# A change to a kernel

A Trainium2 kernel in raw Bass. Each change is traced through the code before it is run; then its result is given, and at the end why.

## The inputs

From the reference program:

~~~python
kernel_name = 'mk_hybrid_d1_jaxref_r8_07c625'
~~~

The reference program's inputs, by name, type and shape:

~~~text
L0_attn_a_x: float32 [16, 256, 128]
L0_attn_a_wq: float32 [128, 128]
L0_attn_a_wk: float32 [128, 128]
L0_attn_a_wv: float32 [128, 128]
L0_attn_b_w_q: float32 [16, 64, 128]
L0_attn_b_w_k: float32 [16, 64, 128]
L0_attn_b_w_v: float32 [16, 64, 128]
L0_attn_b_w_o: float32 [1024, 128]
L0_ffn_W1: float32 [8, 128, 512]
L0_ffn_b1: float32 [8, 512]
L0_ffn_W2: float32 [8, 512, 128]
L0_ffn_b2: float32 [8, 128]
L0_ffn_Wr: float32 [128, 8]
L0_ffn_br: float32 [8]
~~~

## The kernel

This version passes the check below. Parts that the changes do not touch are left out, as marked.

~~~python
from contextlib import ExitStack
import numpy as np
import concourse.bass as bass
from concourse import mybir
F32 = mybir.dt.float32
F32R = mybir.dt.float32r
BF16 = mybir.dt.bfloat16
I32 = mybir.dt.int32
ALU = mybir.AluOpType
ACT = mybir.ActivationFunctionType
AX = mybir.AxisListType
P = 128
NB, M, D = 16, 256, 128
TPB = M // P
NT = NB * TPB
H, DK = 16, 64
NPAIR = H // 2
E, F = 8, 512
FC = F // P
GROUPS = 2
GB = NB // GROUPS
GT = GB * TPB
NJ = GT + E - 1
NL = GROUPS * NJ
W1W = F + FC
W2W = FC * D + D
RING = 4
EPS = 1e-5
SCALE_A = float(1.0 / np.sqrt(np.float32(D)))
SCALE_B = float(1.0 / np.sqrt(np.float32(DK)))
MASKED, HIGHEST = -3.0e38, 3.4e38
YCHUNKS = ((0, 6), (6, 12), (12, 18), (18, NJ))
XCHUNKS = ((0, 4), (4, NJ))
C_ID, C_UP, C_ONE = 0, P, 2 * P
C_ZERO, C_MASK = 3 * P, 4 * P
C_E8 = 5 * P
C_SCAN = C_E8 + E
C_TILE = C_SCAN + E * GT
C_W = C_TILE + NJ * E
def one_pass(ap):
    return ap.bitcast(F32R)
def ds(i, n=1):
    return bass.ds(i, n)
def fixed(v):
    return isinstance(v, int)
def wait(eng, sem, value):
    if not fixed(value) or value > 0:
        eng.wait_ge(sem, value)
def turns(eng, body, first, last, n=2):
    assert first % n == 0 and last % n == 0
    with eng.Fori(first // n, last // n) as turn:
        for u in range(n):
            body(turn * n + u, u)
def peeled(body, first, last, n=2):
    for s in range(first, last):
        body(s, s % n)
def head_at(h):
    return h ^ 1
def expert_steps(eng, step):
    second = NJ // RING * RING
    peeled(step, 0, 2 * RING, RING)
    turns(eng, step, 2 * RING, second, RING)
    peeled(step, second, second + RING, RING)
    turns(eng, step, second + RING, NL // RING * RING, RING)
    peeled(step, NL // RING * RING, NL + 5, RING)
def has(b, n=NB):
    return not fixed(b) or 0 <= b < n
def build(nc, x, wqk_a, wv_a, rope, w_q, w_k, wv_b, w_o, W1, b1t, W2, b2, Wr, br, cst, out):
    ctx = ExitStack()
    with ctx:
        def sb(name, shape, dt=F32):
            return ctx.enter_context(nc.sbuf_tensor(name, shape, dt))
        def sem(name):
            return ctx.enter_context(nc.semaphore(name))
        xs_dram = [nc.dram_tensor(f"xs_dram{g}", [P * NJ, D], F32, kind="Internal").ap() for g in range(GROUPS)]
        ys_dram = [nc.dram_tensor(f"ys_dram{g}", [P * NJ, D], F32, kind="Internal").ap() for g in range(GROUPS)]
        X = sb("X", [P, NT, D])
        CST = sb("CST", [P, C_W])
# ... lines 79 to 82 left out
        WQK = sb("WQK", [P, 4, D])
        WVA = sb("WVA", [P, D])
        ROPE = sb("ROPE", [P, 2, 2 * M])
        QKh, QKl = (sb(n, [P, H, D]) for n in ("QKh", "QKl"))
        WVBh, WVBl = (sb(n, [P, H * DK]) for n in ("WVBh", "WVBl"))
        WO = sb("WO", [P, NPAIR, D])
        W1S = sb("W1S", [P, E, W1W])
        W2S = sb("W2S", [P, E, W2W])
        WRS = sb("WRS", [P, E])
        BRS = sb("BRS", [P, E])
        LN = {}
        for n in "AFB":
            LN[n] = {
                "stats": sb(f"stats{n}", [P, 2, TPB, 6]), "mv": sb(f"mv{n}", [P, 2, TPB, 2]),
                "var": sb(f"var{n}", [P, 2, TPB]), "rstd": sb(f"rstd{n}", [P, 2, TPB]),
                "out": LN["A"]["out"] if n == "B" else sb(f"ln{n}", [P, 2, TPB, D]),
                "s_stats": sem(f"ln{n}_stats"), "s_mv": sem(f"ln{n}_mv"), "s_var": sem(f"ln{n}_var"),
                "s_rstd": sem(f"ln{n}_rstd"), "s_out": sem(f"ln{n}_out"),
            }
        TOK = sb("TOK", [P, NT, D])
        XY = sb("XY", [P, NL, D])
# ... lines 104 to 114 left out
        xh, xl = (sb(n, [P, 2, M]) for n in ("xh", "xl"))
        g0 = lent[:, 2 * H * DK:2 * H * DK + 2 * P].rearrange("p (a q) -> p a q", a=2)
        gh, gl = (sb(n, [P, 2, P]) for n in ("gh", "gl"))
        nbb, rsb, rib = (sb(n, [P, 4, TPB]) for n in ("nbb", "rsb", "rib"))
        pb = sb("pb", [P, 4, 3 * P])
        pTh, pTl = (sb(n, [P, 2, M]) for n in ("pTh", "pTl"))
        pT1 = lent[:, 2 * H * DK + 2 * P:2 * H * DK + 4 * P].rearrange("p (a q) -> p a q", a=2)
        vh, vl = (sb(n, [P, 2, H * DK]) for n in ("vh", "vl"))
        v1 = lent[:, 0:2 * H * DK].rearrange("p (a c) -> p a c", a=2)
        yT = sb("yT", [P, 2, NPAIR, M])
        WQB = yT[0:DK, 0, :, :].rearrange("p a (c d) -> p (a c) d", c=2)
        WKB = yT[0:DK, 1, :, :].rearrange("p a (c d) -> p (a c) d", c=2)
        WVB = pb.rearrange("p a b -> p (a b)")[:, 0:H * DK]
        yflat = yT.rearrange("p a b m -> p (a b m)")
        w2b2 = yflat[:, 0:RING * W2W].rearrange("p (r w) -> p r w", r=RING)
        hT = yflat[:, RING * W2W:RING * W2W + 2 * F].rearrange("p (a c t) -> p a c t", a=2, c=FC)
        fT = sb("fT", [P, 2, M])
        LG = sb("LG", [P, NT, E])
        GATE = sb("GATE", [P, NT])
        POS = sb("POS", [P, NT], I32)
        TE = sb("TE", [P, NL], I32)
# ... lines 136 to 157 left out
        PS = ctx.enter_context(nc.psum_tensor("PS", [P, 8, 512], F32))
# ... lines 159 to 162 left out
        (a_xT_ps, a_xT, a_qk_ps, a_qks, a_sin, a_rot, a_rope, a_v_ps, a_v, a_scores, a_max, a_nb, a_exp, a_rinv, a_pT_ps, a_pT,
         a_out_ps, a_x) = (sem("a_" + n) for n in (
             "xT_ps", "xT", "qk_ps", "qks", "sin", "rot", "rope", "v_ps", "v", "scores", "max", "nb", "exp", "rinv", "pT_ps", "pT",
             "out_ps", "x"))
        r_xT_ps, r_xT, r_tok, r_lg_ps, r_lg = (sem("r_" + n) for n in ("xT_ps", "xT", "tok", "lg_ps", "lg"))
        r_step, r_exp, r_pre_ps = (sem("r_" + n) for n in ("step", "exp", "pre_ps"))
        scattered = [sem(f"scattered{k}") for k in range(4)]
# ... lines 170 to 175 left out
        b_qk_ps, b_qk, b_qkl, b_wv = (sem(n) for n in ("b_qk_ps", "b_qk", "b_qkl", "b_wv"))
        b_comb, b_xT_ps, b_xT, b_xl, b_v_ps, b_v, b_vl, b_out_ps, b_x = (
            sem("b_" + n) for n in ("comb", "xT_ps", "xT", "xl", "v_ps", "v", "vl", "out_ps", "x"))
        b_g_ps, b_g, b_gl, b_s_ps, b_nb, b_exp, b_rinv, b_p, b_pT_ps, b_pTh, b_pT, b_av, b_y = (
            sem("b_h" + n) for n in ("g_ps", "g", "gl", "s_ps", "nb", "exp", "rinv", "p", "pT_ps", "pTh", "pT", "av", "y"))
# ... lines 181 to 230 left out
        def _(pool):
            nc.gpsimd.memset(XY[:, 0:NJ, :], 0.0).then_inc(s_zero, 1)
            pool.wait_ge(s_castb, 1)
            def rstd(ln, n, slot):
                pool.wait_ge(ln["s_var"], n + 1)
                nc.gpsimd.tensor_tensor(ln["rstd"][:, slot, :], ln["var"][:, slot, :], half[:, :],
                                        ALU.pow).then_inc(ln["s_rstd"], 1)
            def scatter(k, t):
                tile = GT * (k % GROUPS) + t
                nc.gpsimd.indirect_dma_start(
                    out=xs_dram[k % GROUPS], out_offset=bass.IndirectOffsetOnAxis(ap=POS[:, tile:tile + 1], axis=0),
                    in_=TOK[:, tile, :], in_offset=None).then_inc(scattered[k], 16)
            def before_scatters(k):
                pool.wait_ge(r_step, STEPS * (k + 1))
                pool.wait_ge(r_tok, GB * (k + 1))
                if k < GROUPS:
                    pool.wait_ge(s_xs0, 32)
                else:
                    for c in range(len(XCHUNKS)):
                        pool.wait_ge(xs_in[k - GROUPS][c], 16)
            def gather(k, t):
                tile = GT * (k % GROUPS) + t
                nc.gpsimd.indirect_dma_start(
                    out=TOK[:, tile, :], out_offset=None, in_=ys_dram[k % GROUPS],
                    in_offset=bass.IndirectOffsetOnAxis(ap=POS[:, tile:tile + 1], axis=0)
                ).then_inc(gathered[k] if k < 3 else last_gathered[t // 4], 16)
            def attn_a(s, u):
                if has(s):
                    rstd(LN["A"], s, u)
                if has(s - 4):
                    rstd(LN["F"], s - 4, u)
                b = s - 1
                if has(b):
                    pool.wait_ge(a_qks, b + 1)
                    wait(pool, a_rope, b)
                    if fixed(b) and b == 0:
                        pool.wait_ge(s_wa, 48)
                    nc.gpsimd.tensor_tensor(rot[:, 1, :], qks[:, :], ROPE[:, 1, :], ALU.mult).then_inc(a_sin, 1)
# ... lines 269 to 282 left out
            def attn_b(s, u, more=None):
                hb, fb = s - 1, s - 2
                for h in range(H):
                    b, hh = (hb, h - 2) if h >= 2 else (fb, h - 2 + H)
                    if has(b):
                        pool.wait_ge(b_rinv, b * H + (hh + 1))
                        pool.sem_inc(pool_waited)
                        nc.gpsimd.tensor_scalar(pb[:, hh % 4, 0:P], pb[:, hh % 4, 0:P], rib[:, hh % 4, 0:1], 1.0,
                                                ALU.mult, ALU.mult)
                        nc.gpsimd.tensor_scalar(pb[:, hh % 4, P:3 * P], pb[:, hh % 4, P:3 * P], rib[:, hh % 4, 1:2],
                                                1.0, ALU.mult, ALU.mult).then_inc(b_p, 1)
                    if h == 11 and has(fb):
                        rstd(LN["F"], fb + NB, u)
                    if h == 6 and has(s):
                        rstd(LN["B"], s, u)
                    if more is not None:
                        more(h)
            def gather1(h):
                if h == 0:
                    pool.wait_ge(ys_out[1], 16 * len(YCHUNKS))
                gather(1, h)
            def scatter2(h):
                if h == 0:
                    before_scatters(2)
                scatter(2, h)
# ... lines 308 to 323 left out
        def _(act):
            def router_copies(n, tile, slot, bank):
                act.wait_ge(LN["F"]["s_out"], n + 1)
                nc.scalar.copy(TOK[:, ds(tile, TPB), :], LN["F"]["out"][:, slot, :, :]).then_inc(r_tok, 1)
                act.wait_ge(r_xT_ps, n + 1)
                wait(act, r_lg_ps, n - 1)
                nc.scalar.copy(fT[:, slot, :], PS[:, bank, 0:M]).then_inc(r_xT, 1)
            def attn_a(s, u):
                v = (u + 1) % 2
                b = s - 1
                if has(b):
                    act.wait_ge(a_xT_ps, b + 1)
                    wait(act, a_v_ps, b - 1)
                    nc.scalar.copy(xnT[:, v, :], PS[:, 4, 0:M]).then_inc(a_xT, 1)
                b = s - 5
                if has(b):
                    router_copies(b, TPB * b, v, 7)
                b = s - 3
                if has(b):
                    act.wait_ge(a_pT_ps, b + 1)
                    wait(act, a_out_ps, b - 1)
                    nc.scalar.copy(pTa[:, v, :, :], PS[:, 3, :].rearrange("p (t m) -> p t m", t=TPB)).then_inc(a_pT, 1)
                b = s - 1
                if has(b):
                    act.wait_ge(a_qk_ps, b + 1)
                    wait(act, a_sin, b)
                    nc.scalar.copy(qks[:, :], PS[:, 1, :]).then_inc(a_qks, 1)
                b = s - 2
                if has(b):
# ... lines 353 to 361 left out
                if has(b):
                    act.wait_ge(a_v_ps, b + 1)
                    wait(act, a_out_ps, b - 1)
                    nc.scalar.copy(va[:, v, :, :], PS[:, 5, 0:TPB * D].rearrange("p (t d) -> p t d", t=TPB)).then_inc(a_v, 1)
            def route(k):
                act.wait_ge(r_step, STEPS * k + SHIFT_STEP)
                nc.scalar.activation(r_ex[:, :, :], r_sh[:, :, :], ACT.Exp).then_inc(r_exp, 1)
            def experts(layer):
                n0 = NL * layer
                def ring(j):
                    return n0 if fixed(j) and j < 2 else n0 + (j - 1)
                def step(s, u):
                    w, v = u % 2, (u + 1) % 2
                    j = s - 2
                    if has(j, NL):
                        act.wait_ge(f_xT_ps, n0 + (j + 1))
                        wait(act, f_h_ps, ring(j))
                        nc.scalar.copy(xsT[:, w, :], PS[:, 2 + w, 0:P]).then_inc(f_xT, 1)
                    j = s - 3
                    if has(j, NL):
                        act.wait_ge(f_h_ps, n0 + (j + 1))
                        wait(act, f_y_ps, ring(j))
                        for c in range(FC):
                            last = nc.scalar.activation(hT[:, v, c, :], PS[:, v, c * P:(c + 1) * P], ACT.Gelu,
                                                        bias=w1b1[:, v, F + c:F + c + 1])
                        last.then_inc(f_gelu, 1)
                expert_steps(act, step)
            def attn_b(s, u):
                hb, fb, v = s - 1, s - 2, (u + 1) % 2
                for h in range(H):
                    if has(hb):
                        cnt = hb * H + h
                        act.wait_ge(b_g_ps, cnt + 1)
                        wait(act, b_s_ps, cnt - 1)
                        nc.scalar.copy(one_pass(gh[:, h % 2, :]), PS[:, 4 + h % 2, P:M])
                        nc.scalar.copy(g0[:, h % 2, :], PS[:, 4 + h % 2, 0:P]).then_inc(b_g, 1)
                        if h < 4:
                            act.wait_ge(b_v_ps, hb * 4 + (h + 1))
                            if h == 0:
                                wait(act, b_av, (hb - 1) * H)
                            to = (one_pass(vh[:, v, :]), v1[:, v, :])[h % 2]
                            nc.scalar.copy(to[:, (h // 2) * 512:(h // 2) * 512 + 512], PS[:, 6, :]).then_inc(b_v, 1)
                    b, hh = (hb, h - 3) if h >= 3 else (fb, h - 3 + H)
                    if has(b):
                        cnt = b * H + hh
                        act.wait_ge(b_pT_ps, cnt + 1)
                        wait(act, b_av, cnt - 1)
                        nc.scalar.copy(one_pass(pTh[:, hh % 2, :]), PS[:, 2 + hh % 2, 0:M]).then_inc(b_pTh, 1)
                    b, hh = (hb, h - 1) if h >= 1 else (fb, H - 1)
                    if has(b):
                        cnt = b * H + hh
                        act.wait_ge(b_nb, cnt + 1)
                        wait(act, b_pT_ps, cnt - 3)
                        wait(act, b_rinv, cnt - 3)
                        r = hh % 4
                        nc.scalar.activation(pb[:, r, 0:P], PS[:, hh % 2, 0:P], ACT.Exp, bias=nbb[:, r, 0:1],
                                             scale=-1.0, accum_out=rsb[:, r, 0:1])
                        nc.scalar.activation(pb[:, r, P:3 * P], PS[:, hh % 2, P:3 * P], ACT.Exp, bias=nbb[:, r, 1:2],
                                             scale=-1.0, accum_out=rsb[:, r, 1:2]).then_inc(b_exp, 1)
                    if h == 10 and has(s):
                        act.wait_ge(b_xT_ps, s + 1)
                        wait(act, b_s_ps, (s - 1) * H)
                        nc.scalar.copy(one_pass(xh[:, u, :]), PS[:, 6, 0:M])
                        nc.scalar.copy(xnT[:, u, :], PS[:, 6, 0:M]).then_inc(b_xT, 1)
                    if h == 13 and has(fb):
                        router_copies(fb + NB, TPB * fb, u, 6)
            peeled(attn_a, 0, 8)
            turns(act, attn_a, 8, 14)
            route(0)
            turns(act, attn_a, 14, 16)
            peeled(attn_a, 16, NB + 5)
            route(1)
            for q in range(4):
                act.wait_ge(b_qk_ps, q + 1)
                nc.scalar.copy(one_pass(QKh[:, 4 * q:4 * q + 4, :]),
                               PS[:, q, :].rearrange("p (h d) -> p h d", h=4)).then_inc(b_qk, 1)
            act.wait_ge(s_wb, 64)
            nc.scalar.copy(one_pass(WVBh[:, :]), WVB).then_inc(b_wv, 1)
            experts(0)
            peeled(attn_b, 0, 1)
# ... lines 442 to 450 left out
        def _(dve):
# ... lines 452 to 454 left out
            nc.vector.memset(half[:, :], -0.5).then_inc(s_castb, 1)
            def bn_stats(ln, n, tile, slot):
                dve.sem_inc(dve_waited)
                for i in range(TPB):
                    last = nc.vector.bn_stats(ln["stats"][:, slot, i, :], X[:, ds(tile + i), :])
                last.then_inc(ln["s_stats"], 1)
            def bn_aggr(ln, n, slot):
                dve.wait_ge(ln["s_stats"], n + 1)
                dve.sem_inc(dve_waited)
                for i in range(TPB):
                    last = nc.vector.bn_aggr(ln["mv"][:, slot, i, :], ln["stats"][:, slot, i, :])
                last.then_inc(ln["s_mv"], 1)
            def norm_var(ln, n, slot):
                dve.wait_ge(ln["s_mv"], n + 1)
                nc.vector.tensor_scalar(ln["var"][:, slot, :], ln["mv"][:, slot, :, 1], EPS, None,
                                        ALU.add).then_inc(ln["s_var"], 1)
            def norm_stats(ln, n, tile, slot):
                bn_stats(ln, n, tile, slot)
                bn_aggr(ln, n, slot)
                norm_var(ln, n, slot)
            def norm_apply(ln, n, tile, slot):
                dve.wait_ge(ln["s_rstd"], n + 1)
                for i in range(TPB):
                    last = nc.vector.tensor_scalar(ln["out"][:, slot, i, :], X[:, ds(tile + i), :],
                                                   ln["mv"][:, slot, i, 0:1], ln["rstd"][:, slot, i:i + 1],
                                                   ALU.subtract, ALU.mult)
                last.then_inc(ln["s_out"], 1)
            def logits(n, tile, bank):
                dve.wait_ge(r_lg_ps, n + 1)
                nc.vector.tensor_tensor(LG[:, ds(tile, TPB), :],
                                        PS[:, bank, M:M + TPB * E].rearrange("p (t e) -> p t e", t=TPB),
                                        BRS[:, None, :].to_broadcast([P, TPB, E]), ALU.add).then_inc(r_lg, 1)
            def attn_a(s, u):
                v = (u + 1) % 2
# ... lines 489 to 545 left out
            def route(k):
# ... lines 547 to 550 left out
                def then(ins):
                    done[0] += 1
                    ins.then_inc(r_step, 1)
                    dve.wait_ge(r_step, done[0])
                def over_e(ap):
                    return ap.unsqueeze(2).to_broadcast([P, GT, E])
                dve.wait_ge(r_lg, GB * (k + 1))
                then(nc.vector.reduce_max(r_mx[:, :], lg, AX.X))
                then(nc.vector.tensor_tensor(r_sh[:, :, :], lg, over_e(r_mx[:, :]), ALU.subtract))
# ... lines 560 to 570 left out
                dve.wait_ge(r_pre_ps, k + 1)
                then(nc.vector.tensor_copy(r_ps[:, :], PS[:, 7 if k < GROUPS else 6, 0:2 * E * GT]))
                assert done[0] == STEPS * k + READ_STEP
                pre = r_ps[:, 0:E * GT].rearrange("p (e t) -> p e t", e=E)
# ... lines 575 to 604 left out
            def experts(layer):
                n0 = NL * layer
                def ring(j):
                    return n0 if fixed(j) and j < 2 else n0 + (j - 1)
                def step(s, u):
                    v, w, r = (u + 1) % 2, u % 2, u % RING
# ... lines 611 to 619 left out
                    if has(j, NL):
# ... lines 621 to 627 left out
                        nc.vector.tensor_copy(w1b1[:, w, :], W1S[:, ds(e), :])
                        wait(dve, f_y, n0 if fixed(j) and j < RING else n0 + (j - (RING - 1)))
                        nc.vector.tensor_copy(w2b2[:, (u - 2) % RING, :], W2S[:, ds(e), :]).then_inc(f_w, 1)
                    j = s
                    if has(j, NL):
                        for kk in range(GROUPS):
                            for c, (j0, _) in enumerate(XCHUNKS):
                                if fixed(j) and j == (kk * NJ if kk else j0):
                                    dve.wait_ge(xs_in[GROUPS * layer + kk][c], 16)
                        wait(dve, f_xT_ps, ring(j))
                        nc.vector.tensor_copy(xs1[:, w, :], XY[:, ds(j), :]).then_inc(f_in, 1)
                expert_steps(dve, step)
            def combine(tile, s_inc):
                for i in range(TPB):
                    last = nc.vector.scalar_tensor_tensor(
                        out=X[:, ds(tile + i), :], in0=TOK[:, ds(tile + i), :], scalar=GATE[:, ds(tile + i)],
                        in1=X[:, ds(tile + i), :], op0=ALU.mult, op1=ALU.add)
                if s_inc is not None:
                    last.then_inc(s_inc, 1)
            def attn_b(s, u):
                hb, fb, v = s - 1, s - 2, (u + 1) % 2
                for h in range(H):
                    if h % 2 == 0:
                        b, hh = (hb, h - 5) if h >= 5 else (fb, h - 5 + H)
                        if has(b):
                            pair = hh // 2
                            dve.wait_ge(b_av, b * H + (hh + 1))
                            if pair == 0:
                                wait(dve, b_out_ps, b - 1)
                            nc.vector.tensor_copy(yT[:, v if b is hb else u, pair, :],
                                                  PS[:, 7, 0:M]).then_inc(b_y, 1)
                    b, hh = (hb, h - 2) if h >= 2 else (fb, h - 2 + H)
                    if has(b):
                        cnt = b * H + hh
                        dve.wait_ge(b_exp, cnt + 1)
                        wait(dve, b_p, cnt - 3)
                        nc.vector.reciprocal(rib[:, hh % 4, :], rsb[:, hh % 4, :]).then_inc(b_rinv, 1)
                    b, hh = (hb, h - 1) if h >= 1 else (fb, H - 1)
                    if has(b):
                        cnt = b * H + hh
                        dve.wait_ge(b_s_ps, cnt + 1)
                        dve.sem_inc(dve_waited)
                        for c0, c1, m in ((0, P, C_MASK), (P, 3 * P, C_ZERO)):
                            ps = PS[:, hh % 2, c0:c1]
                            last = nc.vector.tensor_tensor_reduce(
                                ps, ps, CST[:, m:m + c1 - c0], -SCALE_B, HIGHEST, ALU.add, ALU.min,
                                nbb[:, hh % 4, c0 // P:c0 // P + 1])
                        last.then_inc(b_nb, 1)
                    if has(hb):
                        dve.wait_ge(b_g, hb * H + (h + 1))
                        nc.vector.tensor_tensor(one_pass(gl[:, h % 2, :]), PS[:, 4 + h % 2, P:M], gh[:, h % 2, :],
                                                ALU.subtract).then_inc(b_gl, 1)
                    b, hh = (hb, h - 3) if h >= 3 else (fb, h - 3 + H)
                    if has(b):
                        cnt = b * H + hh
                        dve.wait_ge(b_pTh, cnt + 1)
                        nc.vector.tensor_tensor(one_pass(pTl[:, hh % 2, :]), PS[:, 2 + hh % 2, 0:M], pTh[:, hh % 2, :],
                                                ALU.subtract)
                        nc.vector.tensor_copy(pT1[:, hh % 2, :], PS[:, 2 + hh % 2, M:3 * P]).then_inc(b_pT, 1)
                    if h in (0, 2) and has(hb):
                        dve.wait_ge(b_v, hb * 4 + (h + 1))
                        c = slice(h // 2 * 512, h // 2 * 512 + 512)
                        nc.vector.tensor_tensor(one_pass(vl[:, v, c]), PS[:, 6, :], vh[:, v, c],
                                                ALU.subtract).then_inc(b_vl, 1)
                    if h == 8 and has(fb):
                        dve.wait_ge(b_out_ps, fb + 1)
                        nc.vector.tensor_tensor(X[:, ds(TPB * fb, TPB), :],
                                                PS[:, 6, 0:TPB * D].rearrange("p (t d) -> p t d", t=TPB),
                                                X[:, ds(TPB * fb, TPB), :], ALU.add).then_inc(b_x, 1)
                    if h == 9 and has(fb):
                        dve.wait_ge(b_x, fb + 1)
                        dve.wait_ge(r_tok, fb + (NB - 1))
                        bn_stats(LN["F"], fb + NB, TPB * fb, u)
                    if h == 10 and has(fb):
                        bn_aggr(LN["F"], fb + NB, u)
                    if h == 11 and has(fb):
                        norm_var(LN["F"], fb + NB, u)
                    if h == 12 and has(fb):
                        norm_apply(LN["F"], fb + NB, TPB * fb, u)
                    if h == 15 and has(fb):
                        logits(fb + NB, TPB * fb, 6)
                    if h == 3 and has(s):
                        if fixed(s) and s in (0, GB):
                            dve.wait_ge(gathered[s // GB], 16 * GT)
                        combine(TPB * s, b_comb)
                    if h == 4 and has(s):
                        dve.wait_ge(b_comb, s + 1)
                        wait(dve, b_xT_ps, s - 1)
                        bn_stats(LN["B"], s, TPB * s, u)
                    if h == 5 and has(s):
                        bn_aggr(LN["B"], s, u)
                    if h == 6 and has(s):
                        norm_var(LN["B"], s, u)
                    if h == 8 and has(s):
                        norm_apply(LN["B"], s, TPB * s, u)
                    if h == 11 and has(s):
                        dve.wait_ge(b_xT, s + 1)
                        nc.vector.tensor_tensor(one_pass(xl[:, u, :]), PS[:, 6, 0:M], xh[:, u, :],
                                                ALU.subtract).then_inc(b_xl, 1)
            peeled(attn_a, 0, 8)
            turns(dve, attn_a, 8, 14)
            route(0)
            turns(dve, attn_a, 14, 16)
            peeled(attn_a, 16, NB + 5)
            route(1)
            for q in range(4):
                dve.wait_ge(b_qk, q + 1)
                nc.vector.tensor_tensor(one_pass(QKl[:, 4 * q:4 * q + 4, :]),
                                        PS[:, q, :].rearrange("p (h d) -> p h d", h=4),
                                        QKh[:, 4 * q:4 * q + 4, :], ALU.subtract).then_inc(b_qkl, 1)
            dve.wait_ge(b_wv, 1)
            nc.vector.tensor_tensor(one_pass(WVBl[:, :]), WVB, WVBh[:, :], ALU.subtract).then_inc(b_qkl, 1)
            experts(0)
            peeled(attn_b, 0, 1)
# ... lines 742 to 751 left out
            for q in range(8):
                if q >= 4:
                    dve.wait_ge(last_gathered[q - 4], 64)
                for b in range(2):
                    combine(4 * q + TPB * b, x_done if b == 1 else None)
        @block.tensor
        def _(pe):
            mm, tr = nc.tensor.matmul, nc.tensor.transpose
            def split(ps, lhs, rhs):
                mm(ps, one_pass(lhs[0]), one_pass(rhs[0]), start=True, stop=False)
                mm(ps, one_pass(lhs[0]), one_pass(rhs[1]), start=False, stop=False)
                return mm(ps, one_pass(lhs[1]), one_pass(rhs[0]), start=False, stop=True)
            def router_T(n, slot, bank):
                pe.wait_ge(LN["F"]["s_out"], n + 1)
                for i in range(TPB):
                    last = tr(PS[:, bank, i * P:(i + 1) * P], LN["F"]["out"][:, slot, i, :], ident)
                last.then_inc(r_xT_ps, 1)
            def router(n, slot, bank):
                pe.wait_ge(r_xT, n + 1)
                for i in range(TPB):
                    last = mm(PS[:, bank, M + i * E:M + (i + 1) * E], fT[:, slot, i * P:(i + 1) * P], WRS[:, :],
                              start=True, stop=True)
                last.then_inc(r_lg_ps, 1)
            def attn_a(s, u):
# ... lines 776 to 784 left out
                if has(b):
                    if fixed(b) and b == 0:
                        pe.wait_ge(s_wr, 32)
                    wait(pe, r_lg, b)
                    router_T(b, v, 7)
                b = s - 3
# ... lines 791 to 799 left out
                if has(b):
# ... lines 801 to 805 left out
                    for i in range(2):
                        for w in range(2):
                            last = mm(PS[:, i, w * M:(w + 1) * M], WQK[:, 2 * w + i, :], xnT[:, v, :],
                                      start=True, stop=True)
                    last.then_inc(a_qk_ps, 1)
                b = s - 2
                if has(b):
                    pe.wait_ge(a_rope, b + 1)
                    wait(pe, a_exp, b)
                    for i in range(TPB):
                        last = mm(PS[:, 2, i * M:(i + 1) * M], qk[:, u, 0, i * P:(i + 1) * P], qk[:, u, 1, :],
                                  start=True, stop=True)
                    last.then_inc(a_scores, 1)
                b = s - 1
                if has(b):
                    wait(pe, a_v, b)
                    for i in range(TPB):
                        last = mm(PS[:, 5, i * D:(i + 1) * D], xnT[:, v, i * P:(i + 1) * P], WVA[:, :],
                                  start=True, stop=True)
                    last.then_inc(a_v_ps, 1)
                b = s - 3
                if has(b):
# ... lines 828 to 830 left out
                    for i in range(TPB):
                        for kc in range(TPB):
                            last = mm(PS[:, 6, i * D:(i + 1) * D], pTa[:, v, kc, i * P:(i + 1) * P],
                                      va[:, v, kc, :], start=kc == 0, stop=kc == TPB - 1)
                    last.then_inc(a_out_ps, 1)
# ... lines 836 to 838 left out
            def route(k):
                pe.wait_ge(r_step, STEPS * k + HOT_STEP)
                bank = 7 if k < GROUPS else 6
                if k >= GROUPS:
                    pe.wait_ge(b_xl, 10 if k == 2 else NB)
                hot = r_hot[:, :, :].rearrange("p e t -> p (e t)")
                mm(PS[:, bank, 0:E * GT], upperb[:, :], hot, start=True, stop=True)
                mm(PS[:, bank, E * GT:2 * E * GT], onesb[:, :], hot, start=True, stop=True).then_inc(r_pre_ps, 1)
                pe.wait_ge(r_step, STEPS * k + READ_STEP)
            def experts(layer):
                n0 = NL * layer
                def ring(j):
                    return n0 if fixed(j) and j < 2 else n0 + (j - 1)
                def step(s, u):
                    v, w, r = (u + 1) % 2, u % 2, u % RING
# ... lines 854 to 860 left out
                    if has(j, NL):
# ... lines 862 to 865 left out
                        for c in range(FC):
                            last = mm(PS[:, v, c * P:(c + 1) * P], w1b1[:, v, c * P:(c + 1) * P], xsT[:, v, :],
                                      start=True, stop=True)
                        last.then_inc(f_h_ps, 1)
                    j = s - 4
                    if has(j, NL):
# ... lines 872 to 874 left out
                        for c in range(FC):
                            last = mm(PS[:, 4 + w, 0:D], hT[:, w, c, :], w2b2[:, r, c * D:(c + 1) * D],
                                      start=c == 0, stop=c == FC - 1)
                        last.then_inc(f_y_ps, 1)
                expert_steps(pe, step)
            def attn_b(s, u):
                hb, fb, v = s - 1, s - 2, (u + 1) % 2
                def scores(b, hh, slot):
                    cnt = b * H + hh
                    pe.wait_ge(b_g, cnt + 1)
                    pe.wait_ge(b_gl, cnt + 1)
                    wait(pe, b_exp, cnt - 1)
                    ps = PS[:, hh % 2, :]
                    mm(ps[:, 0:P], g0[:, hh % 2, :], xnT[:, slot, 0:P], start=True, stop=True)
                    split(ps[:, P:3 * P], (gh[:, hh % 2, :], gl[:, hh % 2, :]), (xh[:, slot, :], xl[:, slot, :])
                          ).then_inc(b_s_ps, 1)
                def transposes(b, hh):
                    cnt = b * H + hh
                    pe.wait_ge(b_p, cnt + 1)
                    wait(pe, b_pT, cnt - 1)
                    for c in range(3):
                        last = tr(PS[:, 2 + hh % 2, c * P:(c + 1) * P], pb[:, hh % 4, c * P:(c + 1) * P], ident)
                    last.then_inc(b_pT_ps, 1)
                def product(b, hh, slot):
                    cnt = b * H + hh
                    pe.wait_ge(b_pT, cnt + 1)
                    if hh == 0:
                        pe.wait_ge(b_v, b * 4 + 4)
                        pe.wait_ge(b_vl, b * 2 + 2)
                    if hh % 2 == 0:
                        wait(pe, b_y, b * NPAIR + hh // 2)
                    head = head_at(hh)
                    q = DK * (head % 2)
                    c = slice((head - 1) * DK if q else head * DK, (head + 1) * DK)
                    split(PS[0:q + DK, 7, 0:M], (vh[:, slot, c], vl[:, slot, c]), (pTh[:, hh % 2, :], pTl[:, hh % 2, :]))
                    c = slice(head * DK, (head + 1) * DK)
                    last = mm(PS[q:q + DK, 7, P:M], v1[:, slot, c], pT1[:, hh % 2, :],
                              start=False, stop=True, skip_group_check=True)
                    last.then_inc(b_av, 1)
                for h in range(H):
                    if has(hb):
                        cnt = hb * H + h
                        if h == 0:
                            pe.wait_ge(b_xT, hb + 1)
                            pe.wait_ge(b_xl, hb + 1)
                        wait(pe, b_g, cnt - 1)
                        wait(pe, b_gl, cnt - 1)
                        split(PS[:, 4 + h % 2, 0:M], (QKh[:, head_at(h), :], QKl[:, head_at(h), :]), (xh[:, v, :], xl[:, v, :])
                              ).then_inc(b_g_ps, 1)
                        if h < 4:
                            if h == 0:
                                if has(s - 3):
                                    pe.wait_ge(r_lg, s + (NB - 2))
                            else:
                                pe.wait_ge(b_v, hb * 4 + h)
                                pe.wait_ge(b_vl, hb * 2 + (h + 1) // 2)
                            i, c = h % 2, h // 2
                            split(PS[:, 6, :], [x_[:, v, i * P:(i + 1) * P] for x_ in (xh, xl)],
                                  [w_[:, c * 512:(c + 1) * 512] for w_ in (WVBh, WVBl)]).then_inc(b_v_ps, 1)
                    if h >= 1 and has(hb):
                        scores(hb, h - 1, v)
                    if h == 0 and has(fb):
                        scores(fb, H - 1, u)
                    if h >= 3 and has(hb):
                        transposes(hb, h - 3)
                    if h < 3 and has(fb):
                        transposes(fb, h - 3 + H)
                    if h >= 4 and has(hb):
                        product(hb, h - 4, v)
                    if h < 4 and has(fb):
                        product(fb, h - 4 + H, u)
                    if h in (6, 7) and has(fb):
                        i = h - 6
                        if i == 0:
                            pe.wait_ge(b_y, fb * NPAIR + NPAIR)
                            if has(hb):
                                pe.wait_ge(b_v, hb * 4 + 4)
                                pe.wait_ge(b_vl, hb * 2 + 2)
                        for pair in range(NPAIR):
                            last = mm(PS[:, 6, i * D:(i + 1) * D], yT[:, u, pair, i * P:(i + 1) * P], WO[:, pair, :],
                                      start=pair == 0, stop=pair == NPAIR - 1)
                        if i == 1:
                            last.then_inc(b_out_ps, 1)
                    if h == 10 and has(s):
                        pe.wait_ge(LN["B"]["s_out"], s + 1)
                        if has(fb):
                            pe.wait_ge(b_x, fb + 1)
                        elif has(hb):
                            pe.wait_ge(b_v, hb * 4 + 4)
                            pe.wait_ge(b_vl, hb * 2 + 2)
                        for i in range(TPB):
                            last = tr(PS[:, 6, i * P:(i + 1) * P], LN["B"]["out"][:, u, i, :], ident)
                        last.then_inc(b_xT_ps, 1)
                    if h == 13 and has(fb):
                        if has(s):
                            pe.wait_ge(b_xl, s + 1)
                        router_T(fb + NB, u, 6)
                    if h == 14 and has(fb):
                        router(fb + NB, u, 6)
            pe.wait_ge(s_cst, 16)
            pe.wait_ge(s_castb, 1)
            peeled(attn_a, 0, 8)
            turns(pe, attn_a, 8, 14)
            route(0)
            turns(pe, attn_a, 14, 16)
            peeled(attn_a, 16, NB + 5)
            route(1)
            pe.wait_ge(s_wb, 64)
            for h in range(H):
                last = mm(PS[:, h // 4, (h % 4) * P:(h % 4 + 1) * P], WQB[:, h, :], WKB[:, h, :],
                          start=True, stop=True)
                if h % 4 == 3:
# ... lines 987 to 997 left out
STEPS, SHIFT_STEP, HOT_STEP, READ_STEP = 28, 2, 6, 9
_OUT = (NB, M, D)
# ... lines 1000 to 1018 left out
def kernel(**inputs):
# ... lines 1020 to 1025 left out
    arrays = {
# ... lines 1027 to 1031 left out
        "w_k": a["attn_b_w_k"],
        "wv_b": a["attn_b_w_v"].reshape(H * DK, D).T,
        "w_o": a["attn_b_w_o"],
        "W1": a["ffn_W1"],
# ... lines 1036 to 1044 left out
    args = [nc.dram_tensor(n, v.shape, mybir.dt.from_np(v.dtype), kind="ExternalInput").ap()
            for n, v in arrays.items()]
    out = nc.dram_tensor("out_dram", _OUT, F32, kind="ExternalOutput").ap()
# ... lines 1048 to 1051 left out
~~~

## The check

Each version is built for the chip and then run in the instruction-level simulator with its race detector on. The run must end, and the outputs must be finite and agree with the reference within bounds. A version can fail by a data race, a semaphore race, a deadlock, NaN or inf, wrong values, a read of memory that it has not written, or a refusal by the build. The simulator fills memory that was never written with NaN and refuses most reads of bytes that still belong to an earlier tile. The race detector takes semaphore waits and drains, with what follows from them, as order. Queue order serves between TensorE's matmuls and transposes, except in the row-tile case below; on another engine it does not order a compute instruction's write after an earlier compute instruction's read, whatever the distance. It also counts as data races, when nothing orders them, two engines on one PSUM bank and 32-partition quadrant, reads included; two matmuls from different row tiles of one tiling mode into one bank and quadrant; and two Pool instructions in which different Q7 cores both read or both write the same 16 partitions, the cores being counted from each operand's start partition. A wait on an engine's compute instruction covers its earlier compute instructions. Most reads of SBUF or PSUM bytes last written under another tensor's name are refused, padding included.

## Change 1, to the kernel above

~~~diff
--- before.py
+++ after.py
@@ -56,6 +56,7 @@
         body(s, s % n)
 def head_at(h):
     return h ^ 1
+V_TURNS = {0: (0, 0), 2: (1, 0), 4: (0, 1), 9: (1, 1)}
 def expert_steps(eng, step):
     second = NJ // RING * RING
     peeled(step, 0, 2 * RING, RING)
@@ -389,18 +390,28 @@
             def attn_b(s, u):
                 hb, fb, v = s - 1, s - 2, (u + 1) % 2
                 for h in range(H):
+                    if h % 2 == 0:
+                        b, hh = (hb, h - 5) if h >= 5 else (fb, h - 5 + H)
+                        if has(b):
+                            pair = hh // 2
+                            act.wait_ge(b_av, b * H + (hh + 1))
+                            if pair == 0:
+                                wait(act, b_out_ps, b - 1)
+                            nc.scalar.copy(yT[:, v if b is hb else u, pair, :],
+                                                  PS[:, 7, 0:M]).then_inc(b_y, 1)
                     if has(hb):
                         cnt = hb * H + h
                         act.wait_ge(b_g_ps, cnt + 1)
                         wait(act, b_s_ps, cnt - 1)
                         nc.scalar.copy(one_pass(gh[:, h % 2, :]), PS[:, 4 + h % 2, P:M])
                         nc.scalar.copy(g0[:, h % 2, :], PS[:, 4 + h % 2, 0:P]).then_inc(b_g, 1)
-                        if h < 4:
-                            act.wait_ge(b_v_ps, hb * 4 + (h + 1))
+                        if h in V_TURNS:
+                            i, c = V_TURNS[h]
+                            act.wait_ge(b_v_ps, hb * 4 + (2 * c + i + 1))
                             if h == 0:
                                 wait(act, b_av, (hb - 1) * H)
-                            to = (one_pass(vh[:, v, :]), v1[:, v, :])[h % 2]
-                            nc.scalar.copy(to[:, (h // 2) * 512:(h // 2) * 512 + 512], PS[:, 6, :]).then_inc(b_v, 1)
+                            to = (one_pass(vh[:, v, :]), v1[:, v, :])[i]
+                            nc.scalar.copy(to[:, c * 512:c * 512 + 512], PS[:, 6, :]).then_inc(b_v, 1)
                     b, hh = (hb, h - 3) if h >= 3 else (fb, h - 3 + H)
                     if has(b):
                         cnt = b * H + hh
@@ -418,7 +429,7 @@
                                              scale=-1.0, accum_out=rsb[:, r, 0:1])
                         nc.scalar.activation(pb[:, r, P:3 * P], PS[:, hh % 2, P:3 * P], ACT.Exp, bias=nbb[:, r, 1:2],
                                              scale=-1.0, accum_out=rsb[:, r, 1:2]).then_inc(b_exp, 1)
-                    if h == 10 and has(s):
+                    if h == 11 and has(s):
                         act.wait_ge(b_xT_ps, s + 1)
                         wait(act, b_s_ps, (s - 1) * H)
                         nc.scalar.copy(one_pass(xh[:, u, :]), PS[:, 6, 0:M])
@@ -647,15 +658,6 @@
             def attn_b(s, u):
                 hb, fb, v = s - 1, s - 2, (u + 1) % 2
                 for h in range(H):
-                    if h % 2 == 0:
-                        b, hh = (hb, h - 5) if h >= 5 else (fb, h - 5 + H)
-                        if has(b):
-                            pair = hh // 2
-                            dve.wait_ge(b_av, b * H + (hh + 1))
-                            if pair == 0:
-                                wait(dve, b_out_ps, b - 1)
-                            nc.vector.tensor_copy(yT[:, v if b is hb else u, pair, :],
-                                                  PS[:, 7, 0:M]).then_inc(b_y, 1)
                     b, hh = (hb, h - 2) if h >= 2 else (fb, h - 2 + H)
                     if has(b):
                         cnt = b * H + hh
@@ -684,9 +686,9 @@
                         nc.vector.tensor_tensor(one_pass(pTl[:, hh % 2, :]), PS[:, 2 + hh % 2, 0:M], pTh[:, hh % 2, :],
                                                 ALU.subtract)
                         nc.vector.tensor_copy(pT1[:, hh % 2, :], PS[:, 2 + hh % 2, M:3 * P]).then_inc(b_pT, 1)
-                    if h in (0, 2) and has(hb):
-                        dve.wait_ge(b_v, hb * 4 + (h + 1))
-                        c = slice(h // 2 * 512, h // 2 * 512 + 512)
+                    if h in (0, 4) and has(hb):
+                        dve.wait_ge(b_v, hb * 4 + (h // 2 + 1))
+                        c = slice(h // 4 * 512, h // 4 * 512 + 512)
                         nc.vector.tensor_tensor(one_pass(vl[:, v, c]), PS[:, 6, :], vh[:, v, c],
                                                 ALU.subtract).then_inc(b_vl, 1)
                     if h == 8 and has(fb):
@@ -720,7 +722,7 @@
                         norm_var(LN["B"], s, u)
                     if h == 8 and has(s):
                         norm_apply(LN["B"], s, TPB * s, u)
-                    if h == 11 and has(s):
+                    if h == 12 and has(s):
                         dve.wait_ge(b_xT, s + 1)
                         nc.vector.tensor_tensor(one_pass(xl[:, u, :]), PS[:, 6, 0:M], xh[:, u, :],
                                                 ALU.subtract).then_inc(b_xl, 1)
@@ -898,9 +900,9 @@
                 def product(b, hh, slot):
                     cnt = b * H + hh
                     pe.wait_ge(b_pT, cnt + 1)
-                    if hh == 0:
-                        pe.wait_ge(b_v, b * 4 + 4)
-                        pe.wait_ge(b_vl, b * 2 + 2)
+                    if hh in (0, H // 2):
+                        pe.wait_ge(b_v, b * 4 + (2 if hh == 0 else 4))
+                        pe.wait_ge(b_vl, b * 2 + (1 if hh == 0 else 2))
                     if hh % 2 == 0:
                         wait(pe, b_y, b * NPAIR + hh // 2)
                     head = head_at(hh)
@@ -921,14 +923,15 @@
                         wait(pe, b_gl, cnt - 1)
                         split(PS[:, 4 + h % 2, 0:M], (QKh[:, head_at(h), :], QKl[:, head_at(h), :]), (xh[:, v, :], xl[:, v, :])
                               ).then_inc(b_g_ps, 1)
-                        if h < 4:
-                            if h == 0:
-                                if has(s - 3):
-                                    pe.wait_ge(r_lg, s + (NB - 2))
-                            else:
-                                pe.wait_ge(b_v, hb * 4 + h)
-                                pe.wait_ge(b_vl, hb * 2 + (h + 1) // 2)
-                            i, c = h % 2, h // 2
+                        if h in V_TURNS:
+                            i, c = V_TURNS[h]
+                            if h == 0 and has(s - 3):
+                                pe.wait_ge(r_lg, s + (NB - 2))
+                            if h > 0:
+                                pe.wait_ge(b_v, hb * 4 + (2 * c + i))
+                                pe.wait_ge(b_vl, hb * 2 + (1 if h < 9 else 2))
+                            if h == 9 and has(fb):
+                                pe.wait_ge(b_x, fb + 1)
                             split(PS[:, 6, :], [x_[:, v, i * P:(i + 1) * P] for x_ in (xh, xl)],
                                   [w_[:, c * 512:(c + 1) * 512] for w_ in (WVBh, WVBl)]).then_inc(b_v_ps, 1)
                     if h >= 1 and has(hb):
@@ -948,20 +951,17 @@
                         if i == 0:
                             pe.wait_ge(b_y, fb * NPAIR + NPAIR)
                             if has(hb):
-                                pe.wait_ge(b_v, hb * 4 + 4)
+                                pe.wait_ge(b_v, hb * 4 + 3)
                                 pe.wait_ge(b_vl, hb * 2 + 2)
                         for pair in range(NPAIR):
                             last = mm(PS[:, 6, i * D:(i + 1) * D], yT[:, u, pair, i * P:(i + 1) * P], WO[:, pair, :],
                                       start=pair == 0, stop=pair == NPAIR - 1)
                         if i == 1:
                             last.then_inc(b_out_ps, 1)
-                    if h == 10 and has(s):
+                    if h == 11 and has(s):
                         pe.wait_ge(LN["B"]["s_out"], s + 1)
-                        if has(fb):
-                            pe.wait_ge(b_x, fb + 1)
-                        elif has(hb):
+                        if has(hb):
                             pe.wait_ge(b_v, hb * 4 + 4)
-                            pe.wait_ge(b_vl, hb * 2 + 2)
                         for i in range(TPB):
                             last = tr(PS[:, 6, i * P:(i + 1) * P], LN["B"]["out"][:, u, i, :], ident)
                         last.then_inc(b_xT_ps, 1)
~~~

### Trace

1. Hunks in order.
 - `V_TURNS` maps h to (i, c): 0→(0,0), 2→(1,0), 4→(0,1), 9→(1,1).
 - ACT `attn_b`: takes over the copy PS bank 7 → `yT`, with waits on `b_av`, `b_out_ps` and increment of `b_y`. V copies (bank 6 → `vh`/`v1`, `b_v`) follow `V_TURNS`. The `xh`/`xnT` copy moves from h 10 to 11.
 - DVE: loses the `yT` copy. `vl` moves from h 0, 2 to 0, 4. `xl` moves from h 11 to 12.
 - PE: `product` waits on V in two halves. V matmuls follow `V_TURNS`. The output projection waits `b_v` 3. The `xT` transposes move to h 11 with one wait.

2. V counts. The index 2c+i runs 0, 1, 2, 3 at h 0, 2, 4, 9, in the order of issue. PE increments `b_v_ps` in that order, and ACT waits `hb*4 + (2*c+i+1)`, that is 1, 2, 3, 4. DVE waits `hb*4 + (h//2 + 1)`: 1 at h 0, 3 at h 4, with c = h//4 = 0, 1. Both are the i = 0 turns, which fill `vh`, so `vl` subtracts the matching half. The counts agree.

3. Bank 6 through a middle step (s = 5, hb = 4, fb = 3).
 - h 0: PE waits `r_lg` ≥ 19, the logits of step 4 (n = 2+16), plus `b_xT`, `b_xl` ≥ 5.
 - h 2: `b_v` 17, `b_vl` 9, so both readers of turn 0 are done.
 - h 4: `b_v` 18; turn 1 has no DVE reader.
 - h 6: `b_v` 19, `b_vl` 10, the readers of turn 2.
 - h 9: the same two and `b_x` 4, DVE's read of the projection.
 - h 11: `b_v` 20, ACT's read of turn 3; turn 3 has no DVE reader.
 - h 13: `b_xl` 6, and `b_xl` follows `b_xT`.
 - h 14: `router` waits `r_xT`.
 
 Every PE write comes after the readers before it. ACT and DVE do not read the bank together, since DVE waits on `b_v` or `b_xT` first.

4. Bank 6 at the edges. At s = 1 there is no fb: h 9 waits `b_v` 3 and `b_vl` 2, and h 11 waits `b_v` 4. With `has(s)` and s ≥ 1, `has(hb)` holds, so the removed `b_x` branch at h 11 is covered by h 9. At s = 16 `has(s)` fails, so h 11 is skipped and h 13 does not wait `b_xl`. Can `router_T` then overwrite turn 3 under ACT's read? PE at h 12 runs `product(hb, 8)`, which waits `b_v` at `b * 4 + 4` before h 13, so the read is finished.

5. s = 17 needs care, because `b_y` no longer comes from DVE. PE at h 6 writes bank 6 without an `r_lg` wait (hb = 16 is out), and DVE's `logits` of step 16, h 15 read that bank. Formerly `b_y` was a DVE increment later than it. Now PE at h 1 runs `product(fb, 13)`, waiting `b_pT` of head 13; DVE issues that copy at h 0 of step 17, after the logits. A wait on an engine's compute instruction covers its earlier compute instructions, so the order remains.

6. Waits lost by DVE: `b_av` and `b_out_ps` at pair 0.
 - `pTl`/`pT1` of slot hh % 2 were last read by product hh-2. DVE waits `b_pTh` cnt+1, and ACT issues that copy only after `wait(act, b_av, cnt - 1)`, so product hh-2 is complete.
 - `vl` needs block hb-2's products: ACT at h 0 waits `b_av` ≥ (hb-1)*16 before the `b_v` that DVE awaits.
 - `gl`: ACT's `gh` copy waits `b_s_ps` cnt-1, and DVE waits `b_g` after it.
 - Later `w2b2` writes over `yT` in layer 2: DVE at h 8 waits `b_out_ps` fb+1 for the last block, which follows PE's `b_y` wait and its reads.

7. `yT` as written by ACT. Slot reuse: block b waits `b_out_ps` ≥ b-1, so block b-2's projection has read the slot. The region earlier held `w2b2` (DVE) and `hT`. ACT's first copy waits `b_av`, from PE after its expert matmuls, which consume those weights. The experts' PE waits are partly left out; that handover is not guessed at beyond this. The bytes all belong to tensor `yT`, and an fp32 ScalarE copy from PSUM to SBUF is legal: the Trainium skill's PSUM page lists ScalarE as a reader of any dtype.

8. Bank 7. The pair complete at hh odd is copied at h = hh+5. Product hh+1 at PE h = hh+5 waits `b_y` ≥ b*8+(hh+1)/2, exactly that copy. For hh = 0 at PE h 4 the wait is `b_y` ≥ b*8, and ACT's last pair of fb goes at the head of its h 4, needing product 15 from PE h 3. Reader and writer remain apart.

9. Can ACT's in-order queue block? The copy at the head of ACT h needs PE h-1's product hh = h-5, whose `b_pT` comes from DVE h-2 after ACT h-2. PE h-1 also asks for `b_g` h-2 and `b_exp` through head h-4, all from ACT h-2 or before. At h 9, ACT needs `b_v_ps` 4; PE needs `b_x` from DVE h 8, which needs `b_out_ps` from PE h 7, which needs `b_y` from ACT h 4 and `b_vl` from DVE h 4. At DVE h 8, `b_g` and `b_pTh` come from ACT h 8, which has already been passed. No edge runs backward. At h 11, PE wants `s_out` (DVE 8, Pool 6) and `b_v` 4 (ACT 9); ACT 11, DVE 12 and PE 13 follow in turn.

10. Products with half of V. hh 0..7 give heads 0..7 after `h ^ 1`; the widest slice ends at 512, inside c = 0, covered by `b_v` 2 and `b_vl` 1. hh 8 gives head 9, columns 512:640, after `b_v` 4 and `b_vl` 2. Both token halves of c = 0 (turns 0 and 1) are therefore written before they are read.

11. `xh`/`xnT` at h 11: ACT waits `b_s_ps` ≥ (s-1)*16, which includes score 15 of block s-2 at PE h 0, later than that block's V turn at h 9 of step s-1. So the late V read of `xh`/`xl` is covered, and DVE's `xl` follows through `b_xT`. LN B's output slot is rewritten only after `b_xT_ps` s-1, so the later transposes are safe.

12. `route(2)`/`route(3)` use bank 6 with `b_xl` 10 or 16, and hot bits that follow `r_lg`. Their call sites are left out, but a boundary after step 9 fits, and the V turns of that step are closed by PE's own waits.

13. No fault emerges. The riskiest new access is turn 3 of V in bank 6 at h 9, above all at s = 16, closed by `pe.wait_ge(b_v, b * 4 + (2 if hh == 0 else 4))` at hh = 8; next is s = 17, closed by `b_pT`. The version is expected to pass, with the left-out users of `lent` and `b_y` as the remaining doubt.

Verdict before the run: it passes the check (chance of passing: 85 in 100).

### Result

The version passed the check.

## Why change 1 passed

A near version failed with a data race:

~~~text
PsumBankConflict: PSUM bank conflict (core 0): PE WRITE(PS) and the earlier DVE READ(PS) both use PSUM bank 7, partitions 0-31, and nothing orders them: the earlier instruction is DVE instruction #655 and engine PE is only synchronized with DVE instructions through #652.
Prior Instruction I-5995 : DVE TensorCopy wait:S[b_hav]>=2 out=[dt.float32@yT_set:[[4096, 128], [1, 256]]] in=[dt.float32@PS_set+3584:[[4096, 128], [1, 256]]]  update:S[b_hy]++1
[cut]
~~~

From that version to this one (the hunks that bear on the fault; one other is left out):

~~~diff
--- before.py
+++ after.py
@@ -650,14 +659,4 @@
                 hb, fb, v = s - 1, s - 2, (u + 1) % 2
                 for h in range(H):
-                    if h % 2 == 0:
-                        b, hh = (hb, h - 5) if h >= 5 else (fb, h - 5 + H)
-                        if has(b):
-                            pair = hh // 2
-                            dve.wait_ge(b_av, b * H + (hh + 1))
-                            if pair == 0:
-                                wait(dve, b_out_ps, b - 1)
-                            y0 = pair % 2 * M
-                            nc.vector.tensor_copy(yT[:, v if b is hb else u, pair, :],
-                                                  PS[:, 7, y0:y0 + M]).then_inc(b_y, 1)
                     b, hh = (hb, h - 2) if h >= 2 else (fb, h - 2 + H)
                     if has(b):
@@ -906,12 +905,11 @@
                         pe.wait_ge(b_vl, b * 2 + (1 if hh == 0 else 2))
                     if hh % 2 == 0:
-                        wait(pe, b_y, b * NPAIR + (hh // 2 - 1))
-                    y0 = hh // 2 % 2 * M
+                        wait(pe, b_y, b * NPAIR + hh // 2)
                     head = head_at(hh)
                     q = DK * (head % 2)
                     c = slice((head - 1) * DK if q else head * DK, (head + 1) * DK)
-                    split(PS[0:q + DK, 7, y0:y0 + M], (vh[:, slot, c], vl[:, slot, c]), (pTh[:, hh % 2, :], pTl[:, hh % 2, :]))
+                    split(PS[0:q + DK, 7, 0:M], (vh[:, slot, c], vl[:, slot, c]), (pTh[:, hh % 2, :], pTl[:, hh % 2, :]))
                     c = slice(head * DK, (head + 1) * DK)
-                    last = mm(PS[q:q + DK, 7, y0 + P:y0 + M], v1[:, slot, c], pT1[:, hh % 2, :],
+                    last = mm(PS[q:q + DK, 7, P:M], v1[:, slot, c], pT1[:, hh % 2, :],
                               start=False, stop=True, skip_group_check=True)
                     last.then_inc(b_av, 1)
~~~

The place most easily broken is PSUM bank 7, where PE accumulates each head pair and another engine copies it to `yT`. The passing version moves that copy to ACT and keeps `wait(pe, b_y, b * NPAIR + hh // 2)`. At even `hh` this count is every earlier copy: 1 at `hh` 2 of block 0, 8 at `hh` 0 of block 1. The ACT copy itself waits `b_av` at `hh + 1` for odd `hh`, so both products of the pair are finished. Reader and writer alternate.

The near version placed alternate pairs at `y0 = pair % 2 * M` and waited only `b * NPAIR + (hh // 2 - 1)`. For block 0, `hh` 2 the value is 0, which the `wait` helper skips. The blamed copy waits `S[b_hav]>=2` and reads `PS_set+3584` = 7 × 512, so it is pair 0 of the first block. The PE write is likely the pair 1 split at columns 256 onward; the message does not print it. Disjoint columns do not help. The deciding rule, in the message and the Trainium skill's PSUM page, is that two engines conflict per bank and 32-partition quadrant. Returning to the full count removed the conflict; the engine of the copy is secondary.

The trace in hindsight. The forecast was right. Step 8 decided it: product hh+1 waits `b_y` for "exactly that copy", recounted as 1 for `hh` 2 of block 0. No step's conclusion is false. Step 3's reason is short, since DVE's reads of bank 6 at h 8 and h 15 wait on `b_out_ps` and `r_lg_ps`, not on `b_v` or `b_xT`; PE's own waits order those two. The bank 6 counts for s = 5 recount to `r_lg` 19, `b_v` 17, 18, 19, 20 and `b_vl` 9, 9, 10, and the s = 16 and s = 17 orders hold. Step 13 ranked bank 6 as riskiest, while the near version broke on bank 7, which step 8 had already closed.

Steps 7 and 12 rested partly on left-out lines: the experts' handover of the `yT` bytes and the call sites of `route(2)` and `route(3)`. The pass settles both for the simulator, along with the doubt about `lent` and `b_y`; chip behaviour is not run.

To carry over. When a PSUM evacuation moves to another engine or is double-buffered inside one bank, count the writer's wait against every earlier read of that bank and quadrant, since separate columns give no protection.
